# Layer 0 recurrence: moving the final combination for beta from the vector engine to the tensor engine, with the vector steps reordered

A Trainium2 kernel in raw Bass, reviewed for correctness before it was run.

## The reference

~~~python
import numpy as np
import jax
import jax.numpy as jnp
def _softmax(x, axis=-1):
    return jax.nn.softmax(x, axis=axis)
def _gelu(x):
    return jax.nn.gelu(x, approximate=True)
def _silu(x):
    return jax.nn.silu(x)
def _sigmoid(x):
    return jax.nn.sigmoid(x)
def _layernorm(x, axis=-1, eps=1e-5):
    m = jnp.mean(x, axis=axis, keepdims=True)
    v = jnp.var(x, axis=axis, keepdims=True)
    return (x - m) / jnp.sqrt(v + eps)
def _scatter_add(tgt, idx, src, axis=0):
    return tgt.at[idx].add(src)
def _segment_sum(src, seg, n):
    return jax.ops.segment_sum(src, seg, n)
kernel_name = 'mk_conv_preact_d2_conv_nhwc128_a2073f'
def setup_inputs(seed: int = 0):
    np.random.seed(seed)
    _w = jnp.asarray
    def _rec_inputs():
        import jax
        import jax.numpy as jnp
        _gk = jax.random.key(seed)
        x = -0.000125 + 0.9999 * jax.random.normal(jax.random.fold_in(_gk, 1), (16, 128, 128, 128), jnp.float32)
        return x
    x = _rec_inputs()
    def _L0_conv_setup():
        import jax, jax.numpy as jnp
        import numpy as np
        B, H, W, C, K, T = (16, 128, 128, 64, 7, 16)
        C2 = 2 * C
        def _pad_and_fft(kr, ki, h, w, k):
            kern = kr + 1j * ki
            ph = (h - k) // 2
            pw = (w - k) // 2
            padded = jnp.pad(kern, ((0, 0), (ph, h - k - ph), (pw, w - k - pw)))
            return jnp.fft.fft2(padded, axes=(-2, -1))
        key = jax.random.key(seed)
        ks = jax.random.split(key, 12)
        d = {'x_ri': jax.random.normal(ks[0], (B, H, W, C2), jnp.float32), 'Wf': jax.random.normal(ks[1], (C2, C2), jnp.float32) * 0.05, 'bf': jnp.zeros((C2,), jnp.float32), 'Wi': jax.random.normal(ks[2], (C2, C2), jnp.float32) * 0.05, 'bi': jnp.zeros((C2,), jnp.float32), 'Wd': jax.random.normal(ks[3], (C2, C2), jnp.float32) * 0.05, 'bd': jnp.zeros((C2,), jnp.float32), 'A_real': jax.random.normal(ks[4], (C, K, K), jnp.float32) * 0.02, 'A_imag': jax.random.normal(ks[5], (C, K, K), jnp.float32) * 0.02, 'B_real': jax.random.normal(ks[6], (C, K, K), jnp.float32) * 0.02, 'B_imag': jax.random.normal(ks[7], (C, K, K), jnp.float32) * 0.02}
        return d
    _L0_conv_all = _L0_conv_setup()
    _L0_conv_in = {k: v for k, v in _L0_conv_all.items() if k in ('Wf', 'bf', 'Wi', 'bi', 'Wd', 'bd', 'A_real', 'A_imag', 'B_real', 'B_imag', )}
    del _L0_conv_all
    def _L1_conv_setup():
        import jax, jax.numpy as jnp
        import numpy as np
        EPS = 1e-06
        def kernel_to_freq_2d(kernel, H, W):
            C, kh, kw = kernel.shape
            th = (jnp.arange(kh) - kh // 2) % H
            tw = (jnp.arange(kw) - kw // 2) % W
            TH, TW = jnp.meshgrid(th, tw, indexing='ij')
            padded = jnp.zeros((C, H, W), dtype=kernel.dtype).at[:, TH, TW].set(kernel)
            return jnp.fft.fft2(padded, axes=(1, 2))
        def heinsen_scan_log(log_coeffs, log_values):
            def op(left, right):
                la, lb = left
                ra, rb = right
                return (la + ra, jnp.logaddexp(ra + lb, rb))
            _, log_h = jax.lax.associative_scan(op, (log_coeffs, log_values), axis=0)
            return log_h
        key = jax.random.key(seed)
        ks = jax.random.split(key, 7)
        B, H, W, C, k = (4, 128, 128, 128, 7)
        fan_in = k * k
        x = jax.random.normal(ks[0], (B, H, W, C), dtype=jnp.float32)
        A_kernel = jax.random.normal(ks[1], (C, k, k), dtype=jnp.float32) / np.sqrt(fan_in)
        B_kernel = jax.random.normal(ks[2], (C, k, k), dtype=jnp.float32) / np.sqrt(fan_in)
        gate_A_kernel = jax.random.normal(ks[3], (C, k, k), dtype=jnp.float32) * 0.02
        gate_B_kernel = jax.random.normal(ks[4], (C, k, k), dtype=jnp.float32) * 0.02
        W_out = jax.random.normal(ks[5], (C, C), dtype=jnp.float32) / np.sqrt(C)
        b_out = jnp.zeros((C,), dtype=jnp.float32)
        return dict(x=x, A_kernel=A_kernel, B_kernel=B_kernel, gate_A_kernel=gate_A_kernel, gate_B_kernel=gate_B_kernel, W_out=W_out, b_out=b_out, T=8)
    _L1_conv_all = _L1_conv_setup()
    _L1_conv_in = {k: v for k, v in _L1_conv_all.items() if k in ('A_kernel', 'B_kernel', 'gate_A_kernel', 'gate_B_kernel', 'W_out', 'b_out', )}
    del _L1_conv_all
    return {
        "x": x,
        "L0_conv_Wf": _L0_conv_in["Wf"],
        "L0_conv_bf": _L0_conv_in["bf"],
        "L0_conv_Wi": _L0_conv_in["Wi"],
        "L0_conv_bi": _L0_conv_in["bi"],
        "L0_conv_Wd": _L0_conv_in["Wd"],
        "L0_conv_bd": _L0_conv_in["bd"],
        "L0_conv_A_real": _L0_conv_in["A_real"],
        "L0_conv_A_imag": _L0_conv_in["A_imag"],
        "L0_conv_B_real": _L0_conv_in["B_real"],
        "L0_conv_B_imag": _L0_conv_in["B_imag"],
        "L1_conv_A_kernel": _L1_conv_in["A_kernel"],
        "L1_conv_B_kernel": _L1_conv_in["B_kernel"],
        "L1_conv_gate_A_kernel": _L1_conv_in["gate_A_kernel"],
        "L1_conv_gate_B_kernel": _L1_conv_in["gate_B_kernel"],
        "L1_conv_W_out": _L1_conv_in["W_out"],
        "L1_conv_b_out": _L1_conv_in["b_out"],
    }
def reference(x, L0_conv_Wf, L0_conv_bf, L0_conv_Wi, L0_conv_bi, L0_conv_Wd, L0_conv_bd, L0_conv_A_real, L0_conv_A_imag, L0_conv_B_real, L0_conv_B_imag, L1_conv_A_kernel, L1_conv_B_kernel, L1_conv_gate_A_kernel, L1_conv_gate_B_kernel, L1_conv_W_out, L1_conv_b_out):
    import jax
    import jax.numpy as jnp
    def _L0_conv_ref(x_ri, Wf, bf, Wi, bi, Wd, bd, A_real, A_imag, B_real, B_imag):
        import jax, jax.numpy as jnp
        import numpy as np
        B, H, W, C, K, T = (16, 128, 128, 64, 7, 16)
        C2 = 2 * C
        def _pad_and_fft(kr, ki, h, w, k):
            kern = kr + 1j * ki
            ph = (h - k) // 2
            pw = (w - k) // 2
            padded = jnp.pad(kern, ((0, 0), (ph, h - k - ph), (pw, w - k - pw)))
            return jnp.fft.fft2(padded, axes=(-2, -1))
        b, h, w, c2 = x_ri.shape
        c = c2 // 2
        k = A_real.shape[-1]
        forget_gate = jax.nn.sigmoid(x_ri @ Wf + bf + 2.0)
        input_gate = jax.nn.sigmoid(x_ri @ Wi + bi)
        delta = jax.nn.softplus(x_ri @ Wd + bd) * 0.1
        A_f = _pad_and_fft(A_real, A_imag, h, w, k)
        B_f = _pad_and_fft(B_real, B_imag, h, w, k)
        A_ri = jnp.concatenate([A_f.real, A_f.imag], 0).transpose(1, 2, 0)[None]
        B_ri = jnp.concatenate([B_f.real, B_f.imag], 0).transpose(1, 2, 0)[None]
        Ar, Ai = (A_ri[..., :c], A_ri[..., c:])
        mag = jnp.sqrt(Ar ** 2 + Ai ** 2 + 1e-08)
        scale = 0.95 * jax.nn.sigmoid(mag) / (mag + 1e-08)
        Ar = Ar * scale
        Ai = Ai * scale
        Br, Bi_ = (B_ri[..., :c], B_ri[..., c:])
        x_r, x_i = (x_ri[..., :c], x_ri[..., c:])
        Bx_r = Br * x_r - Bi_ * x_i
        Bx_i = Br * x_i + Bi_ * x_r
        inp_r = delta[..., :c] * input_gate[..., :c] * Bx_r
        inp_i = delta[..., c:] * input_gate[..., c:] * Bx_i
        fg_r, fg_i = (forget_gate[..., :c], forget_gate[..., c:])
        def step(h_state, _):
            h_r, h_i = h_state
            Ah_r = Ar * h_r - Ai * h_i
            Ah_i = Ar * h_i + Ai * h_r
            return ((fg_r * Ah_r + inp_r, fg_i * Ah_i + inp_i), None)
        h0 = (jnp.zeros_like(x_r), jnp.zeros_like(x_i))
        (h_r, h_i), _ = jax.lax.scan(step, h0, None, length=T)
        return jnp.concatenate([h_r, h_i], axis=-1)
    def _L1_conv_ref(x, A_kernel, B_kernel, gate_A_kernel, gate_B_kernel, W_out, b_out, T):
        import jax, jax.numpy as jnp
        import numpy as np
        EPS = 1e-06
        def kernel_to_freq_2d(kernel, H, W):
            C, kh, kw = kernel.shape
            th = (jnp.arange(kh) - kh // 2) % H
            tw = (jnp.arange(kw) - kw // 2) % W
            TH, TW = jnp.meshgrid(th, tw, indexing='ij')
            padded = jnp.zeros((C, H, W), dtype=kernel.dtype).at[:, TH, TW].set(kernel)
            return jnp.fft.fft2(padded, axes=(1, 2))
        def heinsen_scan_log(log_coeffs, log_values):
            def op(left, right):
                la, lb = left
                ra, rb = right
                return (la + ra, jnp.logaddexp(ra + lb, rb))
            _, log_h = jax.lax.associative_scan(op, (log_coeffs, log_values), axis=0)
            return log_h
        B, H, W, C = x.shape
        def ifft_real(z_bhwc):
            return jnp.fft.ifft2(z_bhwc.transpose(0, 3, 1, 2), axes=(2, 3)).real.transpose(0, 2, 3, 1)
        A_f = kernel_to_freq_2d(A_kernel, H, W).transpose(1, 2, 0)
        B_f = kernel_to_freq_2d(B_kernel, H, W).transpose(1, 2, 0)
        gA_f = kernel_to_freq_2d(gate_A_kernel, H, W).transpose(1, 2, 0)
        gB_f = kernel_to_freq_2d(gate_B_kernel, H, W).transpose(1, 2, 0)
        x_f = jnp.fft.fft2(x.transpose(0, 3, 1, 2), axes=(2, 3)).transpose(0, 2, 3, 1)
        gate_A = jax.nn.sigmoid(ifft_real(gA_f[None] * x_f))
        gate_B = jax.nn.sigmoid(ifft_real(gB_f[None] * x_f))
        a_spatial = ifft_real(jnp.broadcast_to(A_f[None], (B, H, W, C)))
        b_spatial = ifft_real(B_f[None] * x_f)
        a_t = a_spatial * gate_A
        b_t = b_spatial * gate_B
        gate_seq = jnp.tile(a_t[None], (T, 1, 1, 1, 1))
        h_tilde_seq = jnp.tile(b_t[None], (T, 1, 1, 1, 1))
        log_z = -jax.nn.softplus(-gate_seq)
        log_coeffs = -jax.nn.softplus(gate_seq)
        log_values = log_z + jnp.log(jax.nn.softplus(h_tilde_seq) + EPS)
        log_h = heinsen_scan_log(log_coeffs, log_values)
        h_final = jnp.exp(log_h[-1])
        return h_final @ W_out + b_out
    def _gn(v, G=32, eps=1e-5):
        B_, H_, W_, C_ = v.shape
        g = v.reshape(B_, H_, W_, G, C_ // G)
        m = jnp.mean(g, axis=(1, 2, 4), keepdims=True)
        s = jnp.var(g, axis=(1, 2, 4), keepdims=True)
        return ((g - m) / jnp.sqrt(s + eps)).reshape(v.shape)
    def _ln_c(v, eps=1e-6):
        m = jnp.mean(v, axis=-1, keepdims=True)
        s = jnp.var(v, axis=-1, keepdims=True)
        return (v - m) / jnp.sqrt(s + eps)
    def _ln_t(v, eps=1e-5):
        m = jnp.mean(v, axis=-1, keepdims=True)
        s = jnp.var(v, axis=-1, keepdims=True)
        return (v - m) / jnp.sqrt(s + eps)
    def _to_tokens(v):
        B_, H_, W_, C_ = v.shape
        return v.reshape(B_, H_ * W_, C_)
    def _from_tokens(t, like):
        return t.reshape(like.shape)
    x = x + _L0_conv_ref(_gn(x), L0_conv_Wf, L0_conv_bf, L0_conv_Wi, L0_conv_bi, L0_conv_Wd, L0_conv_bd, L0_conv_A_real, L0_conv_A_imag, L0_conv_B_real, L0_conv_B_imag)
    x = x + _L1_conv_ref(_gn(x), L1_conv_A_kernel, L1_conv_B_kernel, L1_conv_gate_A_kernel, L1_conv_gate_B_kernel, L1_conv_W_out, L1_conv_b_out, 8)
    return x
_drawn_inputs = setup_inputs
def setup_inputs(seed=0):
    import zlib
    import numpy as np
    out = dict(_drawn_inputs(seed))
    spreads = {'L0_conv_bf': (0.0, 0.8),
     'L0_conv_bi': (0.0, 0.8),
     'L0_conv_bd': (0.0, 0.8),
     'L1_conv_b_out': (0.0, 0.1)}
    factors = {'L0_conv_Wf': 8.0,
     'L0_conv_Wi': 8.0,
     'L0_conv_Wd': 8.0,
     'L0_conv_A_real': 8.0,
     'L0_conv_A_imag': 8.0,
     'L0_conv_B_real': 8.0,
     'L0_conv_B_imag': 8.0,
     'L1_conv_A_kernel': 8.0,
     'L1_conv_gate_A_kernel': 8.0,
     'L1_conv_gate_B_kernel': 3.761}
    for name, (base, spread) in spreads.items():
        noise = np.random.default_rng([zlib.crc32(name.encode()), seed]).standard_normal(out[name].shape)
        drawn = base * np.exp(spread * noise) if base else spread * noise
        out[name] = jnp.asarray(drawn.astype(out[name].dtype))
    for name, factor in factors.items():
        out[name] = (out[name] * factor).astype(out[name].dtype)
    return out
~~~

## The kernel before

This version passed the check below.

Parts that the change does not touch are left out, as marked.

~~~python
from contextlib import ExitStack
import numpy as np
import concourse.bass as bass
from concourse import mybir
F32 = mybir.dt.float32
F32R = mybir.dt.float32r
BF16 = mybir.dt.bfloat16
ALU = mybir.AluOpType
ACT = mybir.ActivationFunctionType
AX = mybir.AxisListType
P = 128
B, H, W, C = 16, 128, 128, 128
CH = C // 2
TAPS = 7
G = 32
CG = C // G
WB = 32
NWB = W // WB
TILES = NWB * B
SW = 8
SUBS = WB // SW
HALF = SW * CH
FULL = SW * C
OH = 26
HB = -(-H // OH)
IH = OH + TAPS - 1
EDGE = TAPS // 2
HPAD = HB * OH + TAPS - 1
NQ = 3 * NWB
RW = IH + OH - 1
GN_EPS = 1e-5
TINY = 2.0 ** -63
def view(ap, *dims):
    return bass.AP(ap.tensor, ap.offset, [list(ap.ap[0])] + [list(d) for d in dims])
def stats_of_x(nc, x, rstd_c, nmr_c, ones_n, mask):
    NPX = B * G
    with ExitStack() as ctx:
        img = [ctx.enter_context(nc.sbuf_tensor(f"img{i}", [P, W * C], F32)) for i in range(2)]
        st = ctx.enter_context(nc.sbuf_tensor("xst", [P, B, G, 6], F32))
        dev = ctx.enter_context(nc.sbuf_tensor("xdev", [P, 2, NPX], F32))
        m2 = ctx.enter_context(nc.sbuf_tensor("xm2", [P, NPX], F32))
        mean = ctx.enter_context(nc.sbuf_tensor("xmean", [P, NPX], F32))
        sd = ctx.enter_context(nc.sbuf_tensor("xsd", [P, NPX], F32))
        rs = ctx.enter_context(nc.sbuf_tensor("xrs", [P, NPX], F32))
        mps = ctx.enter_context(nc.psum_tensor("xmean_ps", [P, NPX], F32))
        vps = ctx.enter_context(nc.psum_tensor("xvar_ps", [P, NPX], F32))
        img_in = [ctx.enter_context(nc.semaphore(f"img_in{i}")) for i in range(2)]
        counted = ctx.enter_context(nc.semaphore("counted"))
        mean_ready = ctx.enter_context(nc.semaphore("mean_ready"))
        var_ready = ctx.enter_context(nc.semaphore("var_ready"))
        sd_ready = ctx.enter_context(nc.semaphore("sd_ready"))
        steps = ctx.enter_context(nc.semaphore("xsteps"))
# ... lines 53 to 96 left out
        def _(pe):
            fl = st[:, :, :, :].rearrange("p b g s -> p (b g) s")
            pe.wait_ge(counted, B * G)
            pe.matmul(mps[:, :], ones_n[:, :], fl[:, :, 1], start=True, stop=False)
            pe.matmul(mps[:, :], ones_n[:, :], fl[:, :, 4], start=False, stop=True).then_inc(mean_ready, 1)
            pe.wait_ge(steps, 7)
            pe.matmul(vps[:, :], ones_n[:, :], dev[:, 0, :], start=True, stop=True).then_inc(var_ready, 1)
        @block.scalar
        def _(act):
            act.wait_ge(steps, 8)
            act.activation(sd[:, :], m2[:, :], ACT.Sqrt).then_inc(sd_ready, 1)
def setup(nc, d, s, rows_dram):
    with ExitStack() as ctx:
        raw = ctx.enter_context(nc.sbuf_tensor("bias_raw", [1, 4, C], F32))
        rest = ctx.enter_context(nc.sbuf_tensor("bias_rest", [1, 4, C], F32))
        parts = ctx.enter_context(nc.sbuf_tensor("bias_parts", [1, 3, 4, C], BF16))
        kmraw = ctx.enter_context(nc.sbuf_tensor("km_raw", [2 * TAPS * TAPS, 4 * CH], F32))
        kmsign = ctx.enter_context(nc.sbuf_tensor("km_sign", [2 * TAPS * TAPS, 4 * CH], F32))
        taps = ctx.enter_context(nc.sbuf_tensor("taps", [C, 3, TAPS, TAPS], F32))
        rows = ctx.enter_context(nc.sbuf_tensor("rows", [C, 3, NQ + NWB - 1, RW], F32))
        loaded = ctx.enter_context(nc.semaphore("consts_in"))
        steps = ctx.enter_context(nc.semaphore("setup_steps"))
        placed = ctx.enter_context(nc.semaphore("parts_placed"))
        rows_out = ctx.enter_context(nc.semaphore("rows_out"))
        block = ctx.enter_context(nc.Block())
        @block.sync
        def _(sp):
            n = 0
            for dst, src in ((taps[:, :, :, :], d["taps"]), (raw[:, 0, :], d["bf"]), (raw[:, 1, :], d["bi"]),
                             (raw[:, 2, :], d["bd"]), (raw[:, 3, :], d["b_out"]),
                             (kmraw[:, :], d["km"]), (kmsign[:, :], d["km_sign"]),
                             (s["wfi"][:, 0:C], d["Wf"]), (s["wfi"][:, C:2 * C], d["Wi"]), (s["wd"][:, :], d["Wd"]),
                             (s["wout"][:, :], d["W_out"]), (s["ident"][:, :], d["ident"]),
                             (s["mask"][:, :], d["mask"]), (s["apad"][0:NWB * OH, :, :, :], d["apad"]), (s["count"][:, :, :], d["count"])):
                sp.dma_start(dst, src).then_inc(loaded, 16)
# ... lines 132 to 144 left out
        def _(v):
# ... lines 146 to 155 left out
            for f in range(3):
                step(v.tensor_copy(rows[:, f, NWB:NWB + TAPS, OH - 1:OH - 1 + TAPS], taps[:, f, :, :]))
            step(v.tensor_scalar(raw[:, 0, :], raw[:, 0, :], 2.0, None, ALU.add))
            step(v.tensor_copy(parts[:, 0, :, :], raw[:, :, :]))
            step(v.tensor_tensor(rest[:, :, :], raw[:, :, :], parts[:, 0, :, :], ALU.subtract))
            step(v.tensor_copy(parts[:, 1, :, :], rest[:, :, :]))
            step(v.tensor_tensor(raw[:, :, :], rest[:, :, :], parts[:, 1, :, :], ALU.subtract))
            step(v.tensor_copy(parts[:, 2, :, :], raw[:, :, :]))
            step(v.tensor_tensor(s["km"][:, :], kmraw[:, :], kmsign[:, :], ALU.mult))
            step(v.tensor_scalar(s["nident"][:, :], s["ident"][:, :], -1.0, None, ALU.mult))
            step(v.memset(s["half"][:, :], 0.5))
            step(v.memset(s["scale_o"][:, :], 1.0 - 2.0 ** -8))
            step(v.memset(s["bias_o"][:, :], 1e-6 * (1.0 - 2.0 ** -8)))
V_STEPS = ("m1 m2 fs p t d sp e g t2 b2 a1 v t4 s ep q er g1 y negx nry rx sy snx syd syt u "
           "alpha beta av w n1 n2").split()
V = {n: i + 1 for i, n in enumerate(V_STEPS)}
KV = len(V_STEPS)
A_STEPS = "ev0 ev1 fi0 fi1 sd ln tt d2 t2t2 d4 sq4".split()
A = {n: i + 1 for i, n in enumerate(A_STEPS)}
KA = len(A_STEPS)
NSUB = 2 * SUBS
def layer0(nc, x, x1, basis, s):
    with ExitStack() as ctx:
        def sb(name, shape, dt=F32):
            return ctx.enter_context(nc.sbuf_tensor(name, shape, dt))
        def sem(name):
            return ctx.enter_context(nc.semaphore(name))
# ... lines 183 to 185 left out
        xnT = [sb(f"xnT{i}", [P, SW, P]) for i in range(2)]
        fi = [sb(f"fi{i}", [P, SW, 2 * C]) for i in range(2)]
        ld = [sb(f"ld{i}", [P, FULL]) for i in range(2)]
        NT = 21
        tmp = sb("tmp", [P, NT, HALF])
        ebuf = tmp[0:2 * TAPS * TAPS, 12:20, :].rearrange("p a n -> p (a n)").rearrange("p (w h) -> p w h", h=P)
        m1, m2, n1, n2, sp_, vv, av, fm = (sb(n, [P, FULL]) for n in ("m1", "m2", "n1", "n2", "spg", "vv", "av", "fm"))
        scale, shift = ([sb(f"{n}{i}", [C, 1]) for i in range(2)] for n in ("scale", "shift"))
        pT = ctx.enter_context(nc.psum_tensor("pT", [P, 2, 512], F32))
        pZ = ctx.enter_context(nc.psum_tensor("pZ", [P, 4, 512], F32))
        pD = ctx.enter_context(nc.psum_tensor("pD", [P, 2, 512], F32))
        x_in, x1_out, e_in = [sem(f"x_in{i}") for i in range(2)], sem("x1_out"), sem("e_in")
        pe_xT, pe_z, pe_xn, pe_bx, pe_m, pe_fin = (sem(n) for n in ("pe_xT", "pe_z", "pe_xn", "pe_bx", "pe_m", "pe_fin"))
        v_done, a_done, fm_done, out_done = sem("v_done"), sem("a_done"), sem("fm_done"), sem("out_done")
        scale_set = sem("scale_set")
        tab_pe, tab_v, tab_a = sem("tab_pe"), sem("tab_v"), sem("tab_a")
        block = ctx.enter_context(nc.Block())
        (t, d, tt, d2, e, t2, t2t2, t4, d4, sq4, b2, a1, ss, q, er, ep, g1, y, negx, nry, rx) = (
            tmp[:, i, :] for i in range(NT))
        def vn(sblk, name, back=0):
            return sblk * KV + ((2 - back) * KV + V[name])
        def an(sblk, name, back=0):
            return sblk * KA + ((2 - back) * KA + A[name])
        def xnn(sblk, j, back=0):
            return sblk * 2 + (4 - 2 * back + j + 1)
        def tail_n(sblk, back=0):
            return sblk + (3 - back)
        TV = 27
        TA = 2
        NIT = B * SUBS // NSUB
        def walk(eng, tables, front, middle, tail):
            with eng.Fori(0, NWB) as wb:
                def number(ip, k):
                    return wb * (B * SUBS) + (ip * NSUB + k)
                def body(ip, last):
                    for k in range(NSUB):
                        first = isinstance(ip, int) and ip == 0 and k == 0
                        middle(wb, number(ip, k), k, None if first else number(ip, k - 1), (k - 1) % NSUB)
                        if k < NSUB - 1:
                            front(wb, ip * 2 + (k + 1) // SUBS, wb * (B // 2) + ip, number(ip, k + 1), k + 1)
                        elif not last:
                            front(wb, ip * 2 + 2, wb * (B // 2) + ip + 1, number(ip, k + 1), 0)
                tables(wb)
                front(wb, 0, wb * (B // 2), number(0, 0), 0)
                body(0, False)
                with eng.Fori(1, NIT - 1) as ip:
                    body(ip, False)
                body(NIT - 1, True)
                tail(number(NIT - 1, NSUB - 1), NSUB - 1)
        @block.sync
        def _(sp):
            sp.sem_inc(x1_out, 48)
            with sp.Fori(0, NWB) as wb:
                def load(b, u):
                    sp.dma_start(xt[u][:, :, :],
                                 x.rearrange("b h (k r) c -> b r h k c", r=NWB)[bass.ds(b, 1), bass.ds(wb, 1)]
                                 .rearrange("a e h k c -> (a e h) k c")
                                 ).then_inc(x_in[u], 16)
                def store(b):
                    sp.wait_ge(out_done, tail_n((wb * B + b) * SUBS + SUBS - 1))
                    for row, h0, h1 in ((EDGE, 0, H), (0, H - EDGE, H), (H + EDGE, 0, HPAD - H - EDGE)):
                        dst = x1[:, row:row + h1 - h0, bass.ds(b, 1), bass.ds(wb, 1), :, :].rearrange("g h a e c w -> h g (a e c w)")
# ... lines 248 to 250 left out
                for u in range(2):
                    load(u, u)
                with sp.Fori(0, B // 2 - 1) as ip:
                    for u in range(2):
                        store(ip * 2 + u)
                        load(ip * 2 + (2 + u), u)
                for u in range(2):
                    store(B - 2 + u)
            sp.wait_ge(x1_out, 48 * (TILES + 1))
        @block.tensor
        def _(pe):
            pe.sem_inc(pe_xn, 4)
            pe.sem_inc(pe_fin, 2)
            pe.sem_inc(pe_m, 2)
            pe.sem_inc(tab_pe, 1)
            def tables(wb):
                pe.wait_ge(e_in, (wb + 1) * 16)
                pe.wait_ge(out_done, tail_n(wb * (B * SUBS), back=1))
                for j in range(4):
                    pe.wait_ge(tab_v, wb * TV + (4 * j + 1))
                    for w in range(SW):
                        last = pe.matmul(pZ[:, w // 2, (w % 2) * 256:(w % 2) * 256 + 256],
                                         ebuf[:, j * SW + w, :], s["km"][:, :], start=True, stop=True)
                    last.then_inc(tab_pe, 1)
                pe.wait_ge(tab_v, wb * TV + (16 + 1))
            def front(wb, b, pair, sblk, k):
                par, u, kt = k % 2, k // SUBS, k % SUBS
                if kt == 0:
                    pe.wait_ge(x_in[u], (pair + 1) * 16)
                pe.wait_ge(v_done, vn(sblk, "v", back=1))
                for j in range(2):
                    for w in range(4):
                        last = pe.transpose(pT[:, j, w * P:(w + 1) * P], xt[u][:, kt * SW + 4 * j + w, :], s["ident"][:, :])
                    last.then_inc(pe_xT, 1)
                pe.wait_ge(fm_done, tail_n(sblk, back=2))
                pe.wait_ge(out_done, tail_n(sblk, back=2))
                for j in range(2):
                    pe.wait_ge(a_done, an(sblk, f"ev{j}"))
                    for bank in (2 * j, 2 * j + 1):
                        pe.matmul(pZ[:, bank, :], s["ones3"][0:3, :], s["b_fi"][0:3, :, :], start=True, stop=False)
                        for w in (2 * bank, 2 * bank + 1):
                            last = pe.matmul(pZ[:, bank, (w % 2) * 256:(w % 2) * 256 + 256], xnT[par][:, w, :],
                                             s["wfi"][:, :], start=False, stop=w % 2 == 1)
                    last.then_inc(pe_z, 1)
                pe.wait_ge(v_done, vn(sblk, "sp", back=1))
                for bank in range(2):
                    pe.matmul(pD[:, bank, :], s["ones3"][0:3, :], s["b_d"][0:3, :, :], start=True, stop=False)
                    for w in range(4):
                        last = pe.matmul(pD[:, bank, w * C:(w + 1) * C], xnT[par][:, 4 * bank + w, :],
                                         s["wd"][:, :], start=False, stop=w == 3)
                last.then_inc(pe_z, 1)
                for j in range(2):
                    for w in range(4):
                        last = pe.transpose(pT[:, j, w * P:(w + 1) * P], xnT[par][:, 4 * j + w, :], s["ident"][:, :])
                    last.then_inc(pe_xn, 1)
            def part(ap, i):
                return view(ap[:, i * CH:i * CH + 1], [C, SW], [1, CH])
            def complex_sum(ps, a, b):
                pe.matmul(ps[:, 0, :], s["ident"][:, :], part(a, 0), start=True, stop=False)
                pe.matmul(ps[:, 0, :], s["nident"][:, :], part(b, 1), start=False, stop=True)
                pe.matmul(ps[:, 1, :], s["ident"][:, :], part(a, 1), start=True, stop=False)
                return pe.matmul(ps[:, 1, :], s["ident"][:, :], part(b, 0), start=False, stop=True)
            def m_sum(sblk):
                pe.wait_ge(v_done, vn(sblk, "n2"))
                complex_sum(pZ, n1, n2).then_inc(pe_m, 1)
            def add_up(k, srcs, start, stop):
                u, kt = k // SUBS, k % SUBS
                for j in range(2):
                    for src in srcs:
                        rhs = (xt[u][:, kt * SW + 4 * j:kt * SW + 4 * j + 4, :].rearrange("p w c -> p (w c)") if src is xt
                               else src[:, j * 512:(j + 1) * 512])
                        last = pe.matmul(pZ[:, 2 + j, :], s["ident"][:, :], rhs, start=start and src is srcs[0],
                                         stop=stop and src is srcs[-1])
                return last
            def middle(wb, sblk, k, before, kb):
                pe.wait_ge(a_done, an(sblk, "fi1"))
                if before is not None:
                    m_sum(before)
                pe.wait_ge(v_done, vn(sblk, "m2"))
                complex_sum(pT, m1, m2).then_inc(pe_bx, 1)
                if before is not None:
                    add_up(kb, (av, xt), True, False)
                    pe.wait_ge(fm_done, tail_n(before))
                    add_up(kb, (fm,), False, True).then_inc(pe_fin, 1)
            def tail(sblk, k):
                m_sum(sblk)
                pe.wait_ge(out_done, tail_n(sblk, back=1))
                add_up(k, (av, xt), True, False)
                pe.wait_ge(fm_done, tail_n(sblk))
                add_up(k, (fm,), False, True).then_inc(pe_fin, 1)
            walk(pe, tables, front, middle, tail)
        @block.scalar
        def _(act):
            act.sem_inc(a_done, 2 * KA)
            act.sem_inc(out_done, 2)
            def tables(wb):
                act.wait_ge(tab_v, wb * TV + (1 + 19))
                mag = tmp[:, 0:4, :].rearrange("p a n -> p (a n)")
                sg = tmp[:, 4:8, :].rearrange("p a n -> p (a n)")
                act.activation(mag, tab["A2"][:, :], ACT.Sqrt).then_inc(tab_a, 1)
                act.wait_ge(tab_a, wb * TA + 1)
                act.activation(sg, mag, ACT.Sigmoid).then_inc(tab_a, 1)
            def front(wb, b, pair, sblk, k):
                par, u, kt = k % 2, k // SUBS, k % SUBS
                if kt == 0:
                    for src, dst in ((s["rstd"], scale), (s["nmr"], shift)):
                        act.activation(dst[u][:, :], src[:, bass.ds(b, 1)], ACT.Copy).then_inc(scale_set, 1)
                    act.wait_ge(scale_set, (pair * 2 + u) * 2 + 2)
                for j in range(2):
                    act.wait_ge(pe_xT, sblk * 2 + (j + 1))
                    act.wait_ge(pe_xn, xnn(sblk, 1, back=2))
                    act.activation(xnT[par][:, 4 * j:4 * j + 4, :].rearrange("p a n -> p (a n)"), pT[:, j, :], ACT.Identity,
                                   bias=shift[u][:, :], scale=scale[u][:, :]).then_inc(a_done, 1)
                act.wait_ge(fm_done, tail_n(sblk, back=2))
                for j in range(2):
                    act.wait_ge(pe_z, sblk * 3 + (j + 1))
                    act.activation(fi[par][:, 4 * j:4 * j + 4, :].rearrange("p a n -> p (a n)"),
                                   pZ[:, 2 * j:2 * j + 2, :].rearrange("p a n -> p (a n)"), ACT.Sigmoid).then_inc(a_done, 1)
                act.wait_ge(pe_z, sblk * 3 + 3)
                act.activation(ld[par][:, :], pD[:, :, :].rearrange("p a n -> p (a n)"), ACT.Sigmoid, scale=-1.0).then_inc(a_done, 1)
                act.wait_ge(a_done, an(sblk, "sd"))
                act.activation(ld[par][:, :], ld[par][:, :], ACT.Ln, bias=s["tiny"][:, :]).then_inc(a_done, 1)
            def take(sblk, k):
                kt = k % SUBS
                act.wait_ge(pe_fin, tail_n(sblk))
                if kt == 0:
                    act.wait_ge(x1_out, sblk * (48 // SUBS) + 48)
                act.activation(view(ot[:, 0, kt * SW:kt * SW + 1], [1, SW], [WB, C]),
                               pZ[:, 2:4, :].rearrange("p a (w c) -> p (a w) c", c=C), ACT.Copy).then_inc(out_done, 1)
            def middle(wb, sblk, k, before, kb):
                for name, src, dst in (("t", t, tt), ("d", d, d2), ("t2", t2, t2t2), (None, d2, d4)):
                    if name:
                        act.wait_ge(v_done, vn(sblk, name))
                    else:
                        act.wait_ge(a_done, an(sblk, "d2"))
                    act.activation(dst, src, ACT.Square).then_inc(a_done, 1)
                act.wait_ge(v_done, vn(sblk, "t4"))
                act.activation(sq4, t4, ACT.Square, bias=s["half"][:, :]).then_inc(a_done, 1)
                if before is not None:
                    take(before, kb)
            walk(act, tables, front, middle, take)
        @block.vector
        def _(v):
            v.sem_inc(v_done, 2 * KV)
            v.sem_inc(fm_done, 2)
            v.sem_inc(tab_v, 1)
            tts, tsc = v.tensor_tensor, v.scalar_tensor_tensor
            def tables(wb):
                count = [0]
                def step(ins, wait=True):
                    ins.then_inc(tab_v, 1)
                    count[0] += 1
# ... lines 403 to 405 left out
                Ar, Ai, A2 = tab["Ar"][:, :], tab["Ai"][:, :], tab["A2"][:, :]
                v.wait_ge(v_done, vn(wb * (B * SUBS), "n2", back=1))
                for j in range(4):
                    v.wait_ge(tab_pe, wb * 4 + (2 + j))
                    for i, name in enumerate(("Ar", "Ai", "Br", "Bi")):
                        step(v.tensor_scalar(tab[name][:, j * HALF:(j + 1) * HALF].rearrange("p (w c) -> p w c", c=CH),
                                             view(pZ[:, 0, i * CH:i * CH + 1], [256, SW], [1, CH]),
                                             1.0 if i < 2 else 0.1, None, ALU.mult), wait=i == 3)
                step(tts(rc, Ai, Ai, ALU.mult), wait=False)
                step(tts(A2, Ar, Ar, ALU.mult))
# ... lines 416 to 423 left out
                step(tts(A2, Ar, Ar, ALU.mult))
                step(tts(A2, A2, rc, ALU.add), wait=False)
                assert count[0] == TV
            def pair(ap):
                return view(ap, [CH, SW], [0, 2], [1, CH])
            def w2c(ap):
                return view(ap, [C, SW], [CH, 2], [1, CH])
            def banks(ps):
# ... lines 432 to 434 left out
            def apply_f(sblk, k):
                v.wait_ge(pe_m, tail_n(sblk))
                v.wait_ge(pe_fin, tail_n(sblk, back=1))
                tts(w2c(fm[:, :]), view(fi[k % 2][:, 0, 0:1], [2 * C, SW], [CH, 2], [1, CH]), banks(pZ), ALU.mult).then_inc(fm_done, 1)
            def front(*_):
                pass
            def middle(wb, sblk, k, before, kb):
                par, u, kt = k % 2, k // SUBS, k % SUBS
                last = [0]
                def step(name, ins_fn, follows=False):
                    assert V_STEPS[last[0]] == name, name
                    v.wait_ge(v_done, sblk * KV + (2 * KV + last[0] - (0 if follows else 1)))
                    ins_fn().then_inc(v_done, 1)
# ... lines 448 to 451 left out
                fr, fim = fi[par][:, :, 0:CH], fi[par][:, :, CH:C]
                xn = pT[:, :, :].rearrange("p a n -> p (a n)")
                M1, M2, N1, N2, SP, VV, AV = (z[:, :] for z in (m1, m2, n1, n2, sp_, vv, av))
                if before is None:
                    v.wait_ge(tab_v, wb * TV + (TV + 1))
                v.wait_ge(pe_xn, xnn(sblk, 1))
                step("m1", lambda: tts(w2c(M1), w2c(xn), pair(Br), ALU.mult), True)
                step("m2", lambda: tts(w2c(M2), w2c(xn), pair(Bi), ALU.mult))
                v.wait_ge(a_done, an(sblk, "fi1"))
                step("fs", lambda: tts(b2.rearrange("p (w c) -> p w c", c=CH), fr, fim, ALU.add))
                step("p", lambda: tts(a1.rearrange("p (w c) -> p w c", c=CH), fr, fim, ALU.mult))
                step("t", lambda: tts(t, b2, Ar, ALU.mult))
                step("d", lambda: tts(d, a1, A2, ALU.mult))
                v.wait_ge(a_done, an(sblk, "ln"))
                step("sp", lambda: tsc(SP, ld[par][:, :], -1.0, pD[:, :, :].rearrange("p a n -> p (a n)"), ALU.mult, ALU.max))
                if before is not None:
                    apply_f(before, kb)
                v.wait_ge(a_done, an(sblk, "tt"))
                step("e", lambda: tts(e, tt, d, ALU.subtract))
                step("g", lambda: tts(wc(SP), wc(SP), i_full, ALU.mult))
                step("t2", lambda: tts(t2, e, d, ALU.subtract))
                step("b2", lambda: tts(b2, e, d, ALU.mult))
                step("a1", lambda: tts(a1, t2, t, ALU.mult))
                v.wait_ge(pe_bx, sblk + 1)
                step("v", lambda: tts(w2c(VV), w2c(SP), banks(pT), ALU.mult))
                v.wait_ge(a_done, an(sblk, "t2t2"))
                step("t4", lambda: tsc(t4, d2, -2.0, t2t2, ALU.mult, ALU.add))
                step("s", lambda: tsc(ss, t, 1.0, e, ALU.add, ALU.add))
                v.wait_ge(a_done, an(sblk, "d4"))
                step("ep", lambda: tsc(ep, t4, 1.0, d4, ALU.add, ALU.mult))
                v.wait_ge(a_done, an(sblk, "sq4"))
                step("q", lambda: tsc(q, sq4, 0.75, d4, ALU.add, ALU.subtract))
                step("er", lambda: tsc(er, t, 1.0, d, ALU.add, ALU.mult))
                step("g1", lambda: tts(g1, q, b2, ALU.mult))
                step("y", lambda: tts(y, q, a1, ALU.mult))
                step("negx", lambda: tsc(negx, ep, -1.0, g1, ALU.add, ALU.add))
                step("nry", lambda: tsc(nry, er, -1.0, y, ALU.add, ALU.mult))
                step("rx", lambda: tsc(rx, er, -1.0, negx, ALU.add, ALU.mult))
                step("sy", lambda: tts(ep, ss, y, ALU.mult))
                step("snx", lambda: tts(g1, ss, negx, ALU.mult))
                step("syd", lambda: tts(t2, ep, d, ALU.mult))
                step("syt", lambda: tts(t2t2, ep, t, ALU.mult))
                step("u", lambda: tts(nry, nry, g1, ALU.add))
                step("alpha", lambda: tts(rx, rx, t2, ALU.subtract))
                step("beta", lambda: tts(t2t2, t2t2, nry, ALU.subtract))
                v.wait_ge(pe_fin, tail_n(sblk, back=1))
                step("av", lambda: tts(w2c(AV), pair(rx), w2c(VV), ALU.mult))
                step("w", lambda: tts(w2c(SP), pair(t2t2), w2c(VV), ALU.mult))
                step("n1", lambda: tts(w2c(N1), w2c(SP), pair(Ar), ALU.mult), True)
                step("n2", lambda: tts(w2c(N2), w2c(SP), pair(Ai), ALU.mult))
                assert last[0] == KV
            walk(v, tables, front, middle, apply_f)
def channel_steps(last):
    dve, act = [], []
    for cc in range(CG):
        prep = not (last and cc == CG - 1)
        def of(names, yes=True):
            return [f"{n}{cc}" for n in names.split()] if yes else []
        bn = [[] if last else [f"bn{p}_{b}" for b in part for p in range(2)] for part in BN_PARTS[cc]]
        stats = not last and cc == 2
        dve += (["rs"] if not last and cc == 3 else []) + of("xs xm hl hr", prep) + of("bt0_ bt1_") + bn[0] + of("at")
        dve += ["mean", "de", "do", "m2", "dq", "ds", "vs0", "vs1"] if stats else []
        dve += of("tl", prep) + (["ve"] if stats else []) + of("xl", prep) + of("bt2_ bt3_ c2_ c4_ f0_ f1_ f2_") + bn[1] + of("bt4_")
        act += of("z0_ z1_ ga") + of("ta th xh", prep) + of("z2_ z3_ s1_ c1_") + (["sq"] if stats else []) + of("z4_ sb ln")
    return dve, act
BN_PARTS = (((0, 1, 2), (3, 4, 5, 6)), ((7, 8, 9), (10, 11, 12, 13)), ((14, 15), ()), ((), ()))
NO = NWB * OH
def layer1_conv(nc, x1, hs, rows_dram, s):
    XW = WB + 2
    RWIN = (NQ - 1) * RW + OH
    with ExitStack() as ctx:
        def sb(name, shape, dt=F32):
            return ctx.enter_context(nc.sbuf_tensor(name, shape, dt))
        def sem(name):
            return ctx.enter_context(nc.semaphore(name))
# ... lines 527 to 545 left out
        pG = ctx.enter_context(nc.psum_tensor("pG", [P, 3, 512], F32))
        pB = ctx.enter_context(nc.psum_tensor("pB", [P, 3, 512], F32))
        pA = ctx.enter_context(nc.psum_tensor("pA", [P, 512], F32))
        pS = ctx.enter_context(nc.psum_tensor("pS", [P, 512], F32))
        pe_zg, pe_zb, pe_ga, pe_mean, pe_var = (sem(n) for n in ("pe_zg", "pe_zb", "pe_ga", "pe_mean", "pe_var"))
        v_done, a_done, v_tail, a_tail = sem("cv_done"), sem("ca_done"), sem("cv_tail"), sem("ca_tail")
        xg_in, t_in, hs_out = ([sem(f"{n}{i}") for i in range(2)] for n in ("xg_in", "t_in", "hs_out"))
        first_v, first_a, first_p = sem("first_v"), sem("first_a"), sem("first_p")
        block = ctx.enter_context(nc.Block())
        names = {last: channel_steps(last) for last in (False, True)}
        place = {last: [{n: i + 1 for i, n in enumerate(x)} for x in names[last]] for last in (False, True)}
        KV1, KA1 = (len(x) for x in names[False])
        XG, TI, HO = NWB * 16, NWB * 16, HB * 16
        def vc(g, name, last=False, back=0):
            return g * KV1 + ((1 - back) * KV1 + place[last][0][name])
        def ac(g, name, last=False, back=0):
            return g * KA1 + ((1 - back) * KA1 + place[last][1][name])
        def units(g, cc):
# ... lines 564 to 616 left out
        def _(pe):
# ... lines 618 to 642 left out
            def do(g, gpar, half, first, last):
                for cc in range(CG):
                    par = cc % 2
                    pe.wait_ge(v_done, vc(g, "xl3", back=1) if cc == 0 else vc(g, f"xl{cc - 1}", last))
                    pe.wait_ge(a_done, ac(g, "ga3", back=1) if cc == 0 else ac(g, f"ga{cc - 1}", last))
                    for dist in range(3):
                        m = pe.matmul(pA[0:NO, 0:4 * B], ta[:, dist * NO:(dist + 1) * NO],
# ... lines 650 to 652 left out
                    for hb in range(HB):
                        if hb >= 3:
                            pe.wait_ge(v_done, vc(g, f"bt{hb - 3}_{cc}", last))
                        else:
                            before = (3, 4, 2)[hb]
                            pe.wait_ge(v_done, vc(g, f"bt{before}_3", back=1) if cc == 0 else vc(g, f"bt{before}_{cc - 1}", last))
                        conv(pG, 0, par, hb).then_inc(pe_zg, 1)
                        if cc == 2 and not last and hb == 3:
# ... lines 661 to 668 left out
        def _(act):
# ... lines 670 to 696 left out
            def do(g, gpar, half, first, last):
# ... lines 698 to 703 left out
                for cc in range(CG):
                    par, nxt = cc % 2, (cc + 1) % 2
                    prep = not (last and cc == CG - 1)
                    def z(k):
                        act.wait_ge(pe_zg, units(g, cc) + (k + 1))
                        act.wait_ge(v_done, vc(g, f"bt{k}_3", back=1) if cc == 0 else vc(g, f"bt{k}_{cc - 1}", last))
                        step(f"z{k}_{cc}", act.activation(gate[0:NO, k, :, :].rearrange("p b w -> p (b w)"),
                                                          pG[0:NO, k % 3, :], ACT.Sigmoid))
# ... lines 712 to 744 left out
        def _(v):
# ... lines 746 to 800 left out
            def tail(n, par, ln_count):
# ... lines 802 to 806 left out
                for i in range(2):
                    tsc(fx[0:NO, i, :, :], view(oc[par][0:NO, i * (HB - 1), 0, 0:1], [WB, B], [WB - 1, 2]),
                        1e-6, ff[0:NO, i, :, :], ALU.add, ALU.mult).then_inc(v_tail, 1)
            def do(g, gpar, half, first, last):
                done = [0]
                order = names[last][0]
                def step(name, f, follows=True):
                    assert order[done[0]] == name, (order[done[0]], name)
                    v.wait_ge(v_done, g * KV1 + (KV1 + done[0] - (0 if follows else 1)))
# ... lines 816 to 881 left out
def layer1_out(nc, x1, hs, y, s):
    NB = 4
    NQD = WB // 4
    NT = B // NB * NWB
    with ExitStack() as ctx:
        def sb(name, shape, dt=F32):
            return ctx.enter_context(nc.sbuf_tensor(name, shape, dt))
        def sem(name):
            return ctx.enter_context(nc.semaphore(name))
# ... lines 891 to 894 left out
        pT = [ctx.enter_context(nc.psum_tensor(f"dT{i}", [P, 512], F32)) for i in range(2)]
        pO = [ctx.enter_context(nc.psum_tensor(f"dO{i}", [P, 512], F32)) for i in range(2)]
# ... lines 897 to 943 left out
        def _(pe):
            pe.sem_inc(pe_O, 2)
            def body(pair, ipair, n, u, im, k):
                r = k % 2
                if im == 0 and k == 0:
                    pe.wait_ge(h_in[u], (pair + 1) * (16 * NB))
                pe.wait_ge(a_done, n + 1)
                for w in range(4):
# ... lines 952 to 961 left out
        def _(act):
            act.sem_inc(a_done, 2)
            def body(pair, ipair, n, u, im, k):
                r = k % 2
                act.wait_ge(pe_T, n + 1)
                act.wait_ge(pe_O, n + 1)
                act.activation(view(hT[r][:, 0, P - 1:P], [P, 4], [-1, P]),
                               pT[r][:, :].rearrange("p (w h) -> p w h", h=P), ACT.Copy).then_inc(a_done, 1)
            quads(act, body)
        @block.vector
        def _(v):
            v.sem_inc(v_done, 2)
            def body(pair, ipair, n, u, im, k):
                r, i = k % 2, im % 2
                if k == 0:
# ... lines 977 to 979 left out
                v.tensor_tensor(yt[i][:, 4 * k:4 * k + 4, :], view(xt[i][:, 0, 4 * k:4 * k + 1], [1, 4], [WB, C]),
                                pO[r][:, :].rearrange("p (w c) -> p w c", c=C), ALU.add).then_inc(v_done, 1)
            quads(v, body)
def build(nc, d, y):
    with ExitStack() as ctx:
        def sb(name, shape, dt=F32):
            return ctx.enter_context(nc.sbuf_tensor(name, shape, dt))
# ... lines 987 to 991 left out
        rows_dram = nc.dram_tensor("rows_dram", (C, 3 * (NQ + NWB - 1) * RW), F32).ap()
        x1 = nc.dram_tensor("x1", (G, HPAD, B, NWB, CG, WB), F32).ap()
        hs = nc.dram_tensor("hs", (C, HB * OH, NWB, B * WB), F32).ap()
        with ExitStack() as ctx0:
            def sb0(name, shape, dt=F32):
                return ctx0.enter_context(nc.sbuf_tensor(name, shape, dt))
# ... lines 998 to 1023 left out
def kernel(**inputs):
# ... lines 1025 to 1045 left out
    d = {k[3:]: nc.dram_tensor(k, v.shape, mybir.dt.from_np(v.dtype), kind="ExternalInput").ap() for k, v in arrays.items()}
    y = nc.dram_tensor("out_y", (B, H, W, C), F32, kind="ExternalOutput").ap()
# ... lines 1048 to 1051 left out
~~~

## The change

The vector engine is the busiest engine in layer 0, so two of its 34 steps per sub-block, `u` and `beta`, are taken off it. The tensor engine instead forms beta = syt - nry - snx with three identity matmuls accumulated in bank 0 of `pT`, and the vector step `w` reads beta straight from PSUM. A new semaphore `pe_beta` announces the sum, and the next sub-block's `xn` transposes wait for `w` before they reuse the bank. The remaining vector steps are reordered so that `syt` is ready early and the matmuls overlap with `syd`, `rx`, `alpha` and `av`.

~~~diff
--- before.py
+++ after.py
@@ -165,10 +165,10 @@
             step(v.tensor_scalar(s["nident"][:, :], s["ident"][:, :], -1.0, None, ALU.mult))
             step(v.memset(s["half"][:, :], 0.5))
             step(v.memset(s["scale_o"][:, :], 1.0 - 2.0 ** -8))
             step(v.memset(s["bias_o"][:, :], 1e-6 * (1.0 - 2.0 ** -8)))
-V_STEPS = ("m1 m2 fs p t d sp e g t2 b2 a1 v t4 s ep q er g1 y negx nry rx sy snx syd syt u "
-           "alpha beta av w n1 n2").split()
+V_STEPS = ("m1 m2 fs p t d sp e g t2 b2 a1 v t4 s ep q er g1 y negx nry sy snx syt syd rx "
+           "alpha av w n1 n2").split()
 V = {n: i + 1 for i, n in enumerate(V_STEPS)}
 KV = len(V_STEPS)
 A_STEPS = "ev0 ev1 fi0 fi1 sd ln tt d2 t2t2 d4 sq4".split()
 A = {n: i + 1 for i, n in enumerate(A_STEPS)}
@@ -194,9 +194,10 @@
         pT = ctx.enter_context(nc.psum_tensor("pT", [P, 2, 512], F32))
         pZ = ctx.enter_context(nc.psum_tensor("pZ", [P, 4, 512], F32))
         pD = ctx.enter_context(nc.psum_tensor("pD", [P, 2, 512], F32))
         x_in, x1_out, e_in = [sem(f"x_in{i}") for i in range(2)], sem("x1_out"), sem("e_in")
-        pe_xT, pe_z, pe_xn, pe_bx, pe_m, pe_fin = (sem(n) for n in ("pe_xT", "pe_z", "pe_xn", "pe_bx", "pe_m", "pe_fin"))
+        pe_xT, pe_z, pe_xn, pe_bx, pe_m, pe_fin, pe_beta = (
+            sem(n) for n in ("pe_xT", "pe_z", "pe_xn", "pe_bx", "pe_m", "pe_fin", "pe_beta"))
         v_done, a_done, fm_done, out_done = sem("v_done"), sem("a_done"), sem("fm_done"), sem("out_done")
         scale_set = sem("scale_set")
         tab_pe, tab_v, tab_a = sem("tab_pe"), sem("tab_v"), sem("tab_a")
         block = ctx.enter_context(nc.Block())
@@ -221,13 +222,13 @@
                     for k in range(NSUB):
                         first = isinstance(ip, int) and ip == 0 and k == 0
                         middle(wb, number(ip, k), k, None if first else number(ip, k - 1), (k - 1) % NSUB)
                         if k < NSUB - 1:
-                            front(wb, ip * 2 + (k + 1) // SUBS, wb * (B // 2) + ip, number(ip, k + 1), k + 1)
+                            front(wb, ip * 2 + (k + 1) // SUBS, wb * (B // 2) + ip, number(ip, k + 1), k + 1, number(ip, k))
                         elif not last:
-                            front(wb, ip * 2 + 2, wb * (B // 2) + ip + 1, number(ip, k + 1), 0)
+                            front(wb, ip * 2 + 2, wb * (B // 2) + ip + 1, number(ip, k + 1), 0, number(ip, k))
                 tables(wb)
-                front(wb, 0, wb * (B // 2), number(0, 0), 0)
+                front(wb, 0, wb * (B // 2), number(0, 0), 0, None)
                 body(0, False)
                 with eng.Fori(1, NIT - 1) as ip:
                     body(ip, False)
                 body(NIT - 1, True)
@@ -272,9 +273,9 @@
                         last = pe.matmul(pZ[:, w // 2, (w % 2) * 256:(w % 2) * 256 + 256],
                                          ebuf[:, j * SW + w, :], s["km"][:, :], start=True, stop=True)
                     last.then_inc(tab_pe, 1)
                 pe.wait_ge(tab_v, wb * TV + (16 + 1))
-            def front(wb, b, pair, sblk, k):
+            def front(wb, b, pair, sblk, k, before):
                 par, u, kt = k % 2, k // SUBS, k % SUBS
                 if kt == 0:
                     pe.wait_ge(x_in[u], (pair + 1) * 16)
                 pe.wait_ge(v_done, vn(sblk, "v", back=1))
@@ -291,15 +292,18 @@
                         for w in (2 * bank, 2 * bank + 1):
                             last = pe.matmul(pZ[:, bank, (w % 2) * 256:(w % 2) * 256 + 256], xnT[par][:, w, :],
                                              s["wfi"][:, :], start=False, stop=w % 2 == 1)
                     last.then_inc(pe_z, 1)
+                if before is not None:
+                    beta_sum(before)
                 pe.wait_ge(v_done, vn(sblk, "sp", back=1))
                 for bank in range(2):
                     pe.matmul(pD[:, bank, :], s["ones3"][0:3, :], s["b_d"][0:3, :, :], start=True, stop=False)
                     for w in range(4):
                         last = pe.matmul(pD[:, bank, w * C:(w + 1) * C], xnT[par][:, 4 * bank + w, :],
                                          s["wd"][:, :], start=False, stop=w == 3)
                 last.then_inc(pe_z, 1)
+                pe.wait_ge(v_done, vn(sblk, "w", back=1))
                 for j in range(2):
                     for w in range(4):
                         last = pe.transpose(pT[:, j, w * P:(w + 1) * P], xnT[par][:, 4 * j + w, :], s["ident"][:, :])
                     last.then_inc(pe_xn, 1)
@@ -309,8 +313,13 @@
                 pe.matmul(ps[:, 0, :], s["ident"][:, :], part(a, 0), start=True, stop=False)
                 pe.matmul(ps[:, 0, :], s["nident"][:, :], part(b, 1), start=False, stop=True)
                 pe.matmul(ps[:, 1, :], s["ident"][:, :], part(a, 1), start=True, stop=False)
                 return pe.matmul(ps[:, 1, :], s["ident"][:, :], part(b, 0), start=False, stop=True)
+            def beta_sum(sblk):
+                pe.wait_ge(v_done, vn(sblk, "syt"))
+                pe.matmul(pT[:, 0, :], s["ident"][:, :], t2t2, start=True, stop=False)
+                pe.matmul(pT[:, 0, :], s["nident"][:, :], nry, start=False, stop=False)
+                pe.matmul(pT[:, 0, :], s["nident"][:, :], g1, start=False, stop=True).then_inc(pe_beta, 1)
             def m_sum(sblk):
                 pe.wait_ge(v_done, vn(sblk, "n2"))
                 complex_sum(pZ, n1, n2).then_inc(pe_m, 1)
             def add_up(k, srcs, start, stop):
@@ -332,8 +341,9 @@
                     add_up(kb, (av, xt), True, False)
                     pe.wait_ge(fm_done, tail_n(before))
                     add_up(kb, (fm,), False, True).then_inc(pe_fin, 1)
             def tail(sblk, k):
+                beta_sum(sblk)
                 m_sum(sblk)
                 pe.wait_ge(out_done, tail_n(sblk, back=1))
                 add_up(k, (av, xt), True, False)
                 pe.wait_ge(fm_done, tail_n(sblk))
@@ -349,9 +359,9 @@
                 sg = tmp[:, 4:8, :].rearrange("p a n -> p (a n)")
                 act.activation(mag, tab["A2"][:, :], ACT.Sqrt).then_inc(tab_a, 1)
                 act.wait_ge(tab_a, wb * TA + 1)
                 act.activation(sg, mag, ACT.Sigmoid).then_inc(tab_a, 1)
-            def front(wb, b, pair, sblk, k):
+            def front(wb, b, pair, sblk, k, before):
                 par, u, kt = k % 2, k // SUBS, k % SUBS
                 if kt == 0:
                     for src, dst in ((s["rstd"], scale), (s["nmr"], shift)):
                         act.activation(dst[u][:, :], src[:, bass.ds(b, 1)], ACT.Copy).then_inc(scale_set, 1)
@@ -485,19 +495,18 @@
                 step("g1", lambda: tts(g1, q, b2, ALU.mult))
                 step("y", lambda: tts(y, q, a1, ALU.mult))
                 step("negx", lambda: tsc(negx, ep, -1.0, g1, ALU.add, ALU.add))
                 step("nry", lambda: tsc(nry, er, -1.0, y, ALU.add, ALU.mult))
-                step("rx", lambda: tsc(rx, er, -1.0, negx, ALU.add, ALU.mult))
                 step("sy", lambda: tts(ep, ss, y, ALU.mult))
                 step("snx", lambda: tts(g1, ss, negx, ALU.mult))
+                step("syt", lambda: tts(t2t2, ep, t, ALU.mult))
                 step("syd", lambda: tts(t2, ep, d, ALU.mult))
-                step("syt", lambda: tts(t2t2, ep, t, ALU.mult))
-                step("u", lambda: tts(nry, nry, g1, ALU.add))
-                step("alpha", lambda: tts(rx, rx, t2, ALU.subtract))
-                step("beta", lambda: tts(t2t2, t2t2, nry, ALU.subtract))
+                step("rx", lambda: tsc(rx, er, -1.0, negx, ALU.add, ALU.mult))
+                step("alpha", lambda: tts(rx, rx, t2, ALU.subtract), True)
                 v.wait_ge(pe_fin, tail_n(sblk, back=1))
-                step("av", lambda: tts(w2c(AV), pair(rx), w2c(VV), ALU.mult))
-                step("w", lambda: tts(w2c(SP), pair(t2t2), w2c(VV), ALU.mult))
+                step("av", lambda: tts(w2c(AV), pair(rx), w2c(VV), ALU.mult), True)
+                v.wait_ge(pe_beta, sblk + 1)
+                step("w", lambda: tts(w2c(SP), pair(pT[:, 0, :]), w2c(VV), ALU.mult))
                 step("n1", lambda: tts(w2c(N1), w2c(SP), pair(Ar), ALU.mult), True)
                 step("n2", lambda: tts(w2c(N2), w2c(SP), pair(Ai), ALU.mult))
                 assert last[0] == KV
             walk(v, tables, front, middle, apply_f)
~~~

## The check

The check is the build for the chip, then a run in the instruction-level simulator with its race detector on. The run must end, and the outputs must be finite and agree with the reference within bounds. The ways it can end:

A. it passes
B. a data race: two accesses to the same memory (SBUF, PSUM or DRAM) that nothing orders, a PSUM bank conflict among them
C. a semaphore race: a wait that different increments can meet, or an increment or clear that is not ordered with a wait and can change what the wait sees
D. deadlock or hang: instructions wait on each other for ever, whether the build finds the cycle, the simulator stops, or the run times out
E. NaN or inf turns up in an output or on the way
F. wrong values: finite, but they differ from the reference by more than the check allows
G. a read of memory that was never written or still holds another tile's data, or an access out of bounds
H. the build refuses the kernel: no space, an operand or instruction that the hardware rules do not allow, or a check of the builder such as low-precision accumulation
I. the chip stops the program with an error

## The review, before the run

**`pT` bank 0 (highest risk).** For sub-block k the bank now holds, in order, x transposes, `xn`, bx, the x transposes of k+1, beta(k), and `xn`(k+1).
- The x transposes of k+1 wait for `vn(sblk, "v", back=1)`, so bx(k) has been read.
- `beta_sum(before)` comes after the pZ loop, which waits for both `ev0` and `ev1` of k+1. ScalarE has therefore left both banks.
- `w` waits `pe_beta >= sblk + 1`, and the increment sits on the last of the three matmuls.
- The `xn` transposes wait for the new `vn(sblk, "w", back=1)`.
- In `tail`, `beta_sum` waits for `syt`, which follows `v`, so bx has been read. The next `wb` starts after PE has waited for `n2` in `m_sum`, which follows `w`.

No two engines meet in the bank.

**Accumulation.** The first matmul has `start=True` and the other two have `start=False`. All three cover the same 512 fp32 columns of one bank, with no other group in between. Stale bits from the transposes are cleared.

**Operands of the sum.** `t2t2`, `nry` and `g1` are complete at `syt`, because `nry` and `snx` come before it. No later step of k writes them. V rewrites `g1` and `nry` in k+1, after `w`(k) waited for `pe_beta`. ScalarE rewrites `t2t2` after `t2`(k+1), which is ordered the same way.

`ebuf` covers tmp slots 12 to 19, which include `g1` (16) and `nry` (19). Its reload is in lines not shown. SP's last `store` of a `wb` waits for `out_done` of the last sub-block, and that lies behind `pe_fin`, `apply_f`, `m_sum`, `n2`, `w` and `pe_beta`. A reload in the next trip is therefore safe by SP program order alone.

**Counts.** `beta_sum` runs in each `front` that has a `before`, and once in `tail`.
- Per `wb` there are 8 bodies of 8 sub-blocks. The fronts give 63 sums and `tail` gives one, so 64 sums against 64 `w` waits.
- Over four `wb` the total is 256, matching `sblk + 1`.
- `KV` drops from 34 to 32, and both the pre-increment `2 * KV` and `vn` use the symbol.
- `wait_ge(..."w", back=1)` for sub-block 0 is met by the pre-increment.
- `pe_beta` and `v_done` each have one incrementing engine.

**Vector order.** `step` without `follows` waits for all but the immediately preceding step.
- `sy` overwrites `ep` after `negx`, which is two steps back.
- `snx` overwrites `g1` after `negx`.
- `syt` reads `ep` from `sy`, two back.
- `syd` reads `ep` from `sy`, three back.
- `rx` reads `er` and `negx`, both old and intact.
- `alpha` and `av` follow an immediate producer and pass True.
- `w` needs only `VV` and beta, and `SP` was last read in `v`.
- `n1` passes True, and `n2` is two after `w`.

**Deadlock.** `w`(k) needs PE front(k+1). That front needs ev(k+1), fm(k-1), out(k-1), `syt`(k) and x_in.
- ev(k+1) comes from ScalarE after its middle(k), whose inputs precede `syt`(k).
- fm(k-1) is produced after `sp`(k), and out(k-1) after PE middle(k).
- For k = 7, x_in needs the store of the image ending at sub-block 3, which is taken in middle(4).

Nothing in the list waits for `w`(k).

**Operand legality.** `w` has one PSUM input and one SBUF input, which respects the one-PSUM-tensor limit on the PSUM page of the Trainium skill. `pair` on `pT[:, 0, :]` gives three free dims within one bank. All `front` signatures match the new argument, and V's takes `*_`.

**Numerics.** (syt - nry) - snx replaces syt - (nry + snx), through the same fp32 identity and `nident` path that `complex_sum` uses. Only rounding changes.

**Least trust.** The place is the unseen SP lines 248 to 250. A wait there on the removed names `u` or `beta` would stop the build. Every visible `vn` name still exists.

A 88%, B 4%, C 1%, D 2%, E 0.5%, F 1.5%, G 1%, H 2%, I 0%.
Forecast: A.

## The result

The version passed the check.

## Which parts matter

Each of these was run through the same check:

- the change without its part at lines 302 to 302 (from `for j in range(2):`) of the kernel before: failed with a data race ("PsumBankConflict: PSUM bank conflict (core 0): DVE READ(pT) and the earlier PE WRITE(pT) both use PSUM bank 0, partitions 0-31, and nothing orders them: the earlier instruction is PE instruction #111 and engine DVE is only synchronized with PE instructions through #100. Two engines may not access one 2048-byte PSUM bank within the same 32-partition quadrant at the same time, reads included and whether or not their bytes overlap (here partitions 0-127 on PE and 0-127 on DVE): the bank is one single-ported RAM per partition and the hardware does not arbitr")

## Why

The sum for beta borrows bank 0 of `pT`, which already carries the x transposes, the `xn` transposes and the bx sum. The change is safe only if every hand-over of that bank is ordered.

**Vector reads beta, then PE overwrites the bank.** `w`(k) reads `pair(pT[:, 0, :])`. In the same PE `front`(k+1), the `xn` transposes write the bank after the sum. The added `pe.wait_ge(v_done, vn(sblk, "w", back=1))` orders them.

The run without this part decides the point. It failed with a PSUM bank conflict between a DVE read and an earlier PE write of `pT`: "PE instruction #111", with DVE "only synchronized with PE instructions through #100". Ten `pD` matmuls, two banks of one plus four, stand between the last beta matmul and the first `xn` transpose, so a gap of eleven is expected.

The absolute numbers also fit the first trip. Number layer 0's PE matmuls and transposes from 4 at the tables and leave waits unnumbered.

| PE work | Instructions |
|---|---|
| `sem_inc` | 0 to 3 |
| tables | 4 to 35 |
| `front`(0) | 36 to 73 |
| bx(0) | 74 to 77 |
| x transposes of 1 | 78 to 85 |
| pZ | 86 to 97 |
| beta(0) | 98 to 100 |
| `pD` | 101 to 110 |
| first `xn` transpose | 111 |

That numbering rule is inferred from the fit. The older wait for `"sp"` does not help, because `sp` is an early step and `w` a late one.

**ScalarE reads the x transposes, then PE writes beta.** `beta_sum(before)` stands after the pZ loop, whose `pe.wait_ge(a_done, an(sblk, f"ev{j}"))` covers both `ev0` and `ev1`. If it stood before that loop, the sum could overwrite x transposes that ScalarE had not yet read (not run).

**Vector reads bx, then PE writes the bank.** The x transposes wait for `vn(sblk, "v", back=1)`. In `tail`, `syt` comes after `v`.

**No cycle.** In PE order, `beta_sum(before)` comes first and the wait for `w` later. On the vector engine, `v.wait_ge(pe_beta, sblk + 1)` comes just before `w`. PE has therefore already issued what `w` needs. With the two PE lines swapped, PE would wait for `w` while holding back the sum that `w` waits for (not run).

Without `beta_sum(sblk)` in `tail`, PE would wait for `n2` in `m_sum` while the vector engine, earlier in its own order, waited at `w` for a sum that never comes (not run).

**Counts.** Per `wb` the fronts give 8·7 + 7 = 63 sums and `tail` gives one, against 64 `w` steps. That makes 256 over four trips, which matches `sblk + 1`. `V_STEPS` falls from 34 names to 32, and every offset in the lines shown uses `KV`.

**Operands.** `t2t2`, `nry` and `g1` are complete at `syt` and, within one `wb`, are next written in sub-block k+1, after `w`(k) has waited for the sum. `alpha` and `av` now directly follow their producers and were given `True`. Without it, their wait would not cover the step just before them (not run).

**Not settled.** Only one part was removed in a run. The other orderings rest on reading and on the whole version passing. The reload of `ebuf`, whose slots include `g1` and `nry`, lies in lines left out.

## On a chip

The Trainium skill's PSUM page says the hardware does not arbitrate a bank collision, so on a chip the new wait carries the same weight as in the simulator; the page also makes an increment attached to the producing matmul a valid completion signal, which is how `pe_beta` is raised. Nothing shown settles how exactly the chip's fp32 identity matmuls reproduce the removed vector subtraction, or whether the change saves time.

## The review in hindsight

The review was right. The deciding step was listing the uses of `pT` bank 0 in order and naming the line at each hand-over around beta, in particular "The `xn` transposes wait for the new `vn(sblk, "w", back=1)`". The run without that wait shows that no other line orders the read by `w` before the `xn` transposes.

Two other steps did real work. It counted 63 sums from the fronts and one from `tail` against 64 waits. It also checked that nothing PE needs before `beta_sum` depends on `w` of the same sub-block.

It put the least trust in the lines left out, where a wait on a removed step name would have stopped the build. The pass shows that none did.

There is one small gap. The deadlock section lists what `front`(k+1) needs but does not say outright that `beta_sum(before)` precedes the wait for `w` in PE order. The absence of a cycle turns on that placement.

## What to carry to other kernels

When a result moves into a PSUM bank that is already shared in time, write out the bank's uses over one full period and name the wait at every change of engine; the write that follows the new read needs a wait that covers that read. An older wait on an early step of the same consumer does not cover a later read, as the run with the part left out shows. By the PSUM page, order by bank and quadrant, since disjoint bytes do not help.
